# Projection phase: the path of the row modulation (matmul, evacuation, gate clamp, store) and the filling of the ones rows of the keys

A Trainium2 kernel in raw Bass, reviewed for correctness before it was run.

## The reference

~~~python
import numpy as np
import jax
import jax.numpy as jnp
def _softmax(x, axis=-1):
    return jax.nn.softmax(x, axis=axis)
def _gelu(x):
    return jax.nn.gelu(x, approximate=True)
def _silu(x):
    return jax.nn.silu(x)
def _sigmoid(x):
    return jax.nn.sigmoid(x)
def _layernorm(x, axis=-1, eps=1e-05):
    m = jnp.mean(x, axis=axis, keepdims=True)
    v = jnp.var(x, axis=axis, keepdims=True)
    return (x - m) / jnp.sqrt(v + eps)
def _scatter_add(tgt, idx, src, axis=0):
    return tgt.at[idx].add(src)
def _segment_sum(src, seg, n):
    return jax.ops.segment_sum(src, seg, n)
kernel_name = 'mk_adaln_d1_jaxref_r4_48d38d'
def setup_inputs(seed: int=0):
    np.random.seed(seed)
    _w = jnp.asarray
    def _L0_attn_setup():
        import jax, jax.numpy as jnp
        import numpy as np
        B, S, D_IN = (4, 512, 256)
        EMBED, HEADS = (256, 16)
        HEAD_DIM = EMBED // HEADS
        key = jax.random.key(seed)
        k1, k2, k3 = jax.random.split(key, 3)
        x = jax.random.normal(k1, (B, S, D_IN), dtype=jnp.float32)
        lim_qkv = float(np.sqrt(6.0 / (D_IN + 3 * EMBED)))
        lim_o = float(np.sqrt(6.0 / (EMBED + EMBED)))
        w_qkv = jax.random.uniform(k2, (3 * EMBED, D_IN), minval=-lim_qkv, maxval=lim_qkv, dtype=jnp.float32)
        b_qkv = jnp.zeros((3 * EMBED,), dtype=jnp.float32)
        w_o = jax.random.uniform(k3, (EMBED, EMBED), minval=-lim_o, maxval=lim_o, dtype=jnp.float32)
        b_o = jnp.zeros((EMBED,), dtype=jnp.float32)
        return {'x': x, 'w_qkv': w_qkv, 'b_qkv': b_qkv, 'w_o': w_o, 'b_o': b_o}
    _L0_attn_in = _L0_attn_setup()
    def _L0_ffn_setup():
        import jax, jax.numpy as jnp
        import numpy as np
        H = 256
        I = 128
        E = 32
        TOP_K = 6
        N_GROUP = 8
        TOPK_GROUP = 4
        SCALE = 2.5
        N_SHARED = 2
        SI = I * N_SHARED
        B, S = (2, 256)
        key = jax.random.key(seed)
        ks = jax.random.split(key, 8)
        x = jax.random.normal(ks[0], (B, S, H), jnp.float32)
        gate_weight = jax.random.normal(ks[1], (E, H), jnp.float32) * 0.02
        e_score_correction_bias = jax.random.normal(ks[2], (E,), jnp.float32) * 0.01
        experts_gate_up = jax.random.normal(ks[3], (E, 2 * I, H), jnp.float32) * 0.02
        experts_down = jax.random.normal(ks[4], (E, H, I), jnp.float32) * 0.02
        shared_gate_w = jax.random.normal(ks[5], (SI, H), jnp.float32) * 0.02
        shared_up_w = jax.random.normal(ks[6], (SI, H), jnp.float32) * 0.02
        shared_down_w = jax.random.normal(ks[7], (H, SI), jnp.float32) * 0.02
        return {'x': x, 'gate_weight': gate_weight, 'e_score_correction_bias': e_score_correction_bias, 'experts_gate_up': experts_gate_up, 'experts_down': experts_down, 'shared_gate_w': shared_gate_w, 'shared_up_w': shared_up_w, 'shared_down_w': shared_down_w}
    _L0_ffn_in = _L0_ffn_setup()
    _L0_c = _w((lambda *s: np.random.randn(*s).astype(np.float32) * 0.05)(4, 256))
    _L0_wmod = _w((lambda *s: np.random.randn(*s).astype(np.float32) * 0.05)(256, 6 * 256) * 256 ** (-0.5))
    _d = {'L0_attn_x': _L0_attn_in['x'], 'L0_attn_w_qkv': _L0_attn_in['w_qkv'], 'L0_attn_b_qkv': _L0_attn_in['b_qkv'], 'L0_attn_w_o': _L0_attn_in['w_o'], 'L0_attn_b_o': _L0_attn_in['b_o'], 'L0_ffn_gate_weight': _L0_ffn_in['gate_weight'], 'L0_ffn_e_score_correction_bias': _L0_ffn_in['e_score_correction_bias'], 'L0_ffn_experts_gate_up': _L0_ffn_in['experts_gate_up'], 'L0_ffn_experts_down': _L0_ffn_in['experts_down'], 'L0_ffn_shared_gate_w': _L0_ffn_in['shared_gate_w'], 'L0_ffn_shared_up_w': _L0_ffn_in['shared_up_w'], 'L0_ffn_shared_down_w': _L0_ffn_in['shared_down_w'], 'L0_c': _L0_c, 'L0_wmod': _L0_wmod}
    _x0 = _d['L0_attn_x']
    _d['L0_attn_x'] = jax.random.normal(jax.random.fold_in(jax.random.key(seed), 1), (4, 1024, 256), dtype=_x0.dtype)
    del _x0
    return _d
def reference(L0_attn_x, L0_attn_w_qkv, L0_attn_b_qkv, L0_attn_w_o, L0_attn_b_o, L0_ffn_gate_weight, L0_ffn_e_score_correction_bias, L0_ffn_experts_gate_up, L0_ffn_experts_down, L0_ffn_shared_gate_w, L0_ffn_shared_up_w, L0_ffn_shared_down_w, L0_c, L0_wmod):
    def _L0_attn_ref(x, w_qkv, b_qkv, w_o, b_o):
        import jax, jax.numpy as jnp
        import numpy as np
        B, S, D_IN = (4, 512, 256)
        EMBED, HEADS = (256, 16)
        HEAD_DIM = EMBED // HEADS
        b, s, _ = x.shape
        qkv = jnp.einsum('bsi,oi->bso', x, w_qkv) + b_qkv
        qkv = qkv.reshape(b, s, HEADS, 3 * HEAD_DIM).transpose(0, 2, 1, 3)
        q, k, v = jnp.split(qkv, 3, axis=-1)
        scale = 1.0 / jnp.sqrt(jnp.float32(HEAD_DIM))
        attn = jnp.einsum('bhqd,bhkd->bhqk', q, k) * scale
        attn = jax.nn.softmax(attn, axis=-1)
        vals = jnp.einsum('bhqk,bhkd->bhqd', attn, v)
        vals = vals.reshape(b, s, EMBED)
        out = jnp.einsum('bse,oe->bso', vals, w_o) + b_o
        return out
    def _L0_ffn_ref(x, gate_weight, e_score_correction_bias, experts_gate_up, experts_down, shared_gate_w, shared_up_w, shared_down_w):
        import jax, jax.numpy as jnp
        import numpy as np
        H = 256
        I = 128
        E = 32
        TOP_K = 6
        N_GROUP = 8
        TOPK_GROUP = 4
        SCALE = 2.5
        N_SHARED = 2
        SI = I * N_SHARED
        B, S = (2, 256)
        b, s, h = x.shape
        xf = x.reshape(-1, h)
        T = xf.shape[0]
        logits = xf.astype(jnp.float32) @ gate_weight.astype(jnp.float32).T
        scores = jax.nn.sigmoid(logits)
        sfc = scores + e_score_correction_bias[None, :]
        gs = E // N_GROUP
        group_scores = sfc.reshape(T, N_GROUP, gs).max(axis=-1)
        _, gidx = jax.lax.top_k(group_scores, TOPK_GROUP)
        gmask = jnp.zeros((T, N_GROUP), bool).at[jnp.arange(T)[:, None], gidx].set(True)
        smask = jnp.repeat(gmask, gs, axis=1)
        masked = jnp.where(smask, sfc, 0.0)
        _, topk_idx = jax.lax.top_k(masked, TOP_K)
        tw = jnp.take_along_axis(scores, topk_idx, axis=1)
        tw = tw / (tw.sum(-1, keepdims=True) + 1e-20)
        tw = (tw * SCALE).astype(xf.dtype)
        combine = jnp.zeros((T, E), xf.dtype).at[jnp.arange(T)[:, None], topk_idx].add(tw)
        def expert_step(acc, inp):
            gu, dn, c = inp
            g = xf @ gu[:I].T
            u = xf @ gu[I:].T
            o = jax.nn.silu(g) * u @ dn.T
            return (acc + c[:, None] * o, None)
        routed, _ = jax.lax.scan(expert_step, jnp.zeros_like(xf), (experts_gate_up, experts_down, combine.T))
        sh = jax.nn.silu(xf @ shared_gate_w.T) * (xf @ shared_up_w.T)
        shared_out = sh @ shared_down_w.T
        return (routed + shared_out).reshape(b, s, h)
    x = L0_attn_x
    mod = (_silu(L0_c) @ L0_wmod).reshape(L0_c.shape[0], 6, 1, -1)
    sa, ca, ga, sb, cb, gb = (mod[:, 0], mod[:, 1], mod[:, 2], mod[:, 3], mod[:, 4], mod[:, 5])
    ga = (2 * (ga >= 0) - 1) * jnp.maximum(jnp.abs(ga), 0.25)
    gb = (2 * (gb >= 0) - 1) * jnp.maximum(jnp.abs(gb), 0.25)
    h = _layernorm(x, axis=-1) * (1 + ca) + sa
    x = x + ga * _L0_attn_ref(h, L0_attn_w_qkv, L0_attn_b_qkv, L0_attn_w_o, L0_attn_b_o)
    h = _layernorm(x, axis=-1) * (1 + cb) + sb
    x = x + gb * _L0_ffn_ref(h, L0_ffn_gate_weight, L0_ffn_e_score_correction_bias, L0_ffn_experts_gate_up, L0_ffn_experts_down, L0_ffn_shared_gate_w, L0_ffn_shared_up_w, L0_ffn_shared_down_w)
    return x
_drawn_inputs = setup_inputs
def setup_inputs(seed=0):
    import zlib
    import numpy as np
    out = dict(_drawn_inputs(seed))
    spreads = {'L0_attn_b_qkv': (0.0, 0.312), 'L0_attn_b_o': (0.0, 0.314)}
    factors = {'L0_attn_w_qkv': 4.29,
     'L0_ffn_gate_weight': 8.0,
     'L0_ffn_e_score_correction_bias': 8.0,
     'L0_ffn_experts_gate_up': 8.0,
     'L0_ffn_experts_down': 8.0,
     'L0_ffn_shared_gate_w': 8.0,
     'L0_ffn_shared_up_w': 8.0,
     'L0_ffn_shared_down_w': 8.0}
    for name, (base, spread) in spreads.items():
        noise = np.random.default_rng([zlib.crc32(name.encode()), seed]).standard_normal(out[name].shape)
        drawn = base * np.exp(spread * noise) if base else spread * noise
        out[name] = jnp.asarray(drawn.astype(out[name].dtype))
    for name, factor in factors.items():
        out[name] = (out[name] * factor).astype(out[name].dtype)
    return out
~~~

## The kernel before

This version passed the check below.

Parts that the change does not touch are left out, as marked.

~~~python
import itertools
from contextlib import ExitStack
import concourse.bass as bass
from concourse import mybir
from concourse.alu_op_type import AluOpType as ALU
ACT = mybir.ActivationFunctionType
F32 = mybir.dt.float32
BF16 = mybir.dt.bfloat16
I32 = mybir.dt.int32
AX = mybir.AxisListType
P = 128
B, S, D = 4, 1024, 256
H, HD = 16, 16
T = B * S
KC = D // P
CH = 512
TPC = CH // P
CPB = S // CH
LN_EPS = 1e-5
HG = 4
NG = H // HG
KT = S // P
HALF = P // 2
TERMS = 3
QROWS = TERMS * HD
Q_PART = ((0, 0, 1), (0, 1, 2))
K_PART = ((0, 1, 0), (2, 1, 0))
HI, MID, LO = range(3)
E, TOPK = 32, 6
GROUPS, TOPG = 8, 4
EPG = E // GROUPS
INTER = 128
SHARED = 256
ROUTED_SCALE = 2.5
WORD = 4
EBITS = 5
TILES = (T * TOPK - E) // P + E
CAP = T + P
LIST_ROWS = E * CAP + E * P
TARGET = D + E
ROW = D + 2 * E
RES_ROWS = T * TOPK + 2 * E * P
QH = S // 512
STEPS = QH * KT
RING = 3
AHEAD = 3
LAST = B * CPB - 1
WINDOW = 2 * STEPS
DIVIDE = 5
VALUES = 38
PROJECT, TURN, GATE, PLACE = 11, 21, 23, 28
PORTIONS = (0, 11, 15, 19, 24)
KEYS = 8
LOWEST = -3.0e38
STRUCK = -3.2e38
FIRST_GUESS = 0x5F3759DF
ROUNDS = 3
CONSTS = 7 + WORD
VALS_LOADS = 2 * KC
QPART = S
GPART = 4 * QPART + KT * HG * 2 * HD
GU_PART = 10
DOWN_PART = 8
LATE = (3, 4, 5)
SURE = 136
class Env:
    pass
def wait(eng, sem, value):
    if not isinstance(value, int) or value > 0:
        eng.wait_ge(sem, value)
class Chain:
    def __init__(self, eng, sem, base=0):
        self.eng, self.sem, self.count, self.links = eng, sem, base, 0
    def link(self, instruction):
        instruction.then_inc(self.sem, 1)
        self.count = self.count + 1
        self.links += 1
        self.eng.wait_ge(self.sem, self.count)
    def then(self, instruction):
        instruction.then_inc(self.sem, 1)
        self.count = self.count + 1
    def ready(self):
        self.eng.wait_ge(self.sem, self.count)
def mean_and_variance(nc, chain, mean, var, diff, stats, varied):
    even, odd = stats[:, :, 1], stats[:, :, 4]
    nc.vector.tensor_tensor(mean, even, odd, ALU.add)
    nc.vector.tensor_tensor(diff, even, odd, ALU.subtract)
    chain.link(nc.vector.tensor_tensor(var, stats[:, :, 2], stats[:, :, 5], ALU.add))
    nc.vector.tensor_scalar(mean, mean, 0.5, None, ALU.mult)
    nc.vector.tensor_scalar(var, var, 1.0 / D, LN_EPS, ALU.mult, ALU.add)
    chain.link(nc.vector.tensor_tensor(diff, diff, diff, ALU.mult))
# ... lines 92 to 99 left out
LOADS = 2 * 2 * 2 * TERMS + 1
def load_group(sp, env, b, g, first=0, end=LOADS):
    n = 0
    for r in range(TERMS):
        for q_or_k, (rows, parts) in enumerate((((env.qa, env.qb), Q_PART), ((env.ka, env.kb), K_PART))):
            for x in range(2):
                for to, part in zip(rows, parts):
                    at = HALF * x + HD * r
                    of = ((g % 2) * HG + x * (HG // 2)) * HD
                    if first <= n < end:
                        sp.dma_start(
                            to[g][at:at + HD],
                            env.qk_parts[q_or_k, part[r], b, g // 2, of:of + HG // 2 * HD, :]
                            .rearrange("(h d) t -> d h t", d=HD)).then_inc(env.loaded[g], 16)
# ... lines 114 to 116 left out
def projection_phase(nc, env):
    NCH = B * CPB
    QKT = 2 * KC
    NARROW = 2 * D
    WIDE = 4 * D
    SHARE = 5
    with ExitStack() as ctx:
        def sb(name, shape, dt):
            return ctx.enter_context(nc.sbuf_tensor(name, shape, dt))
# ... lines 126 to 131 left out
        var = sb("var", [P, 2, TPC], F32)
        newton = sb("newton", [P, 2, TPC], F32)
        xhat = sb("xhat", [P, 2, TPC, D], F32)
        hT = sb("hT", [P, 2, KC, CH], F32)
        full = sb("full", [P, QKT, CH], F32)
        rest = sb("rest", [P, QKT, CH], F32)
        parts = sb("parts", [P, QKT, 3, CH], BF16)
        vst = sb("vst", [P, 2, TPC, H, 2 * HD], F32)
        cT = sb("cT", [P, KC, B], F32)
        scT = sb("scT", [P, KC, B], F32)
        wmod_c = sb("wmod_c", [P, KC, NARROW], F32)
        wmod_r = sb("wmod_r", [P, KC, WIDE], F32)
        mod_rows = sb("mod_rows", [B, 4, D], F32)
        gate_sign, gate_size = (
            env.wide[0:B, GPART * NG + 2 * D * n:GPART * NG + 2 * D * (n + 1)].rearrange("b (n d) -> b n d", n=2)
            for n in range(2))
        psT = ctx.enter_context(nc.psum_tensor("psT", [P, KC, CH], F32))
        psQK = ctx.enter_context(nc.psum_tensor("psQK", [P, QKT, CH], F32))
        psV = ctx.enter_context(nc.psum_tensor("psV", [P, 2, 2, D], F32))
        (varied, std_ok, normed, turned, modulated, qk_done, p0_ok, r_ok, p1_ok, p2_ok, v_done, v_ok, ones_ok,
         ch) = (env.sem("proj_" + n) for n in (
            "varied", "std_ok", "normed", "turned", "modulated", "qk_done", "p0_ok", "r_ok", "p1_ok",
            "p2_ok", "v_done", "v_ok", "ones_ok", "chain"))
        (c_in, wmod_c_in, wmod_r_in, wqkv_in, bqk_in, bv_in, zero, silu, chan, chan_ok, rows_done, rows_ok, gates,
         rows_out, modb_in) = (env.sem("mod_" + n) for n in (
            "c_in", "wmod_c_in", "wmod_r_in", "wqkv_in", "bqk_in", "bv_in", "zero", "silu", "chan", "chan_ok",
            "rows_done", "rows_ok", "gates", "rows_out", "modb_in"))
        wmod = env.wmod.rearrange("(k p) n -> p k n", p=P)
        x_in, v_stored = ([env.sem(f"proj_{n}{u}") for u in range(CPB)] for n in ("x_in", "v_stored"))
        qk_stored = [env.sem(f"proj_qk_stored{j}") for j in range(QKT)]
        x_d = env.x.rearrange("(c i p) d -> c p i d", i=TPC, p=P)
        def over_batches(eng, body):
            body(0, False)
            with eng.Fori(1, B - 1) as b:
                body(b, False)
            body(B - 1, True)
        block = ctx.enter_context(nc.Block())
        @block.sync
        def _(sp):
            def load(c, u):
                wait(sp, normed, c - 1)
                sp.dma_start(xin[:, u], x_d[c]).then_inc(x_in[u], 16)
            def store(c, b, u):
                for j in range(QKT):
                    sp.wait_ge(p2_ok, QKT * c + j + 1)
                    sp.dma_start(env.qk_parts[j // KC, :, b, j % KC, :, u * CH:(u + 1) * CH].rearrange("s p t -> p s t"),
                                 parts[:, j]).then_inc(qk_stored[j], 16)
                sp.wait_ge(v_ok, 2 * (c + 1))
                for g in range(NG):
                    sp.dma_start(env.v_d[b, g, :, u * TPC:(u + 1) * TPC],
                                 vst[:, u, :, g * HG:(g + 1) * HG, :].rearrange("p i h n -> p i (h n)")
                                 ).then_inc(v_stored[u], 16)
            def fetch_queries_keys(c):
                if c == CPB:
                    sp.wait_ge(env.key_ones, 2 * NG)
                    for j in range(QKT):
                        sp.wait_ge(qk_stored[j], 16 * CPB)
                    for u in range(CPB):
                        sp.wait_ge(v_stored[u], 16 * NG)
                load_group(sp, env, 0, 0, SHARE * (c - CPB), SHARE * (c - CPB + 1))
            sp.dma_start(cT[:], env.cT.rearrange("(k p) b -> p k b", p=P)).then_inc(c_in, 16)
            load(0, 0)
            sp.dma_start(env.wqkv[:], env.wqkvT.rearrange("s (k p) n -> p s k n", p=P)).then_inc(wqkv_in, 16)
            sp.dma_start(env.bqk[:], env.bqk_d).then_inc(bqk_in, 16)
            sp.dma_start(env.bv_bc[:], env.bv_d.to_broadcast([P, D])).then_inc(bv_in, 16)
            load(1, 1)
            for c in range(NCH):
                if c + 2 < NCH:
                    load(c + 2, c % CPB)
                store(c, c // CPB, c % CPB)
                if c >= CPB:
                    fetch_queries_keys(c)
            for j in range(QKT):
                sp.wait_ge(qk_stored[j], 16 * NCH)
            for u in range(CPB):
                sp.wait_ge(v_stored[u], 16 * NG * B)
        @block.gpsimd
        def _(pool):
            g = nc.gpsimd
            g.memset(env.ident[:], 0.0).then_inc(zero, 1)
            pool.wait_ge(zero, 1)
            g.affine_select(out=env.ident[:], in_=env.ident[:], compare_op=ALU.not_equal, fill=1.0, base=0,
                            pattern=[[-1, P]], channel_multiplier=1).then_inc(zero, 1)
            pool.wait_ge(zero, 2)
            for h in range(NG):
                for x in range(2):
                    at = HALF * x + HALF // 2
                    wait(pool, env.key_ones, 2 * h + x)
                    g.memset(env.ka[h][at:at + HALF // 2], 1.0).then_inc(env.key_ones, 1)
            pool.wait_ge(gates, 5)
            pool.dma_start(env.mod_d[:, :], mod_rows[:].rearrange("b k d -> b (k d)")).then_inc(rows_out, 16)
            pool.wait_ge(rows_out, 16)
            pool.dma_start(env.modb[:].rearrange("p b k d -> p (b k d)"),
                           env.mod_d.rearrange("b n -> (b n)").unsqueeze(0).to_broadcast([P, B * WIDE])
                           ).then_inc(modb_in, 16)
            pool.wait_ge(modb_in, 16)
        @block.vector
        def _(dve):
            LN_LINKS = 8
            def norm(c, b, u):
                chain = Chain(dve, ch, LN_LINKS * c)
                dve.wait_ge(x_in[u], 16 * (b + 1))
                for i in range(TPC):
                    ins = nc.vector.bn_stats(stats[:, u, i], xin[:, u, i])
# ... lines 236 to 240 left out
                for i in range(TPC):
                    ins = nc.vector.tensor_scalar(xhat[:, u, i], xin[:, u, i], mean[:, u, i:i + 1], rstd[:, u, i:i + 1],
                                                  ALU.subtract, ALU.mult)
                ins.then_inc(normed, 1)
            def split(c, j):
                dve.wait_ge(p0_ok, QKT * c + j + 1)
                nc.vector.tensor_tensor(rest[:, j], full[:, j], parts[:, j, HI], ALU.subtract).then_inc(r_ok, 1)
            def split_last(c, j):
                dve.wait_ge(p1_ok, QKT * c + j + 1)
                nc.vector.tensor_tensor(parts[:, j, LO], rest[:, j], parts[:, j, MID], ALU.subtract).then_inc(p2_ok, 1)
            def channel_modulation():
                dve.wait_ge(chan, 1)
                shift_scale = psQK[:, 0, 0:2 * KC * B].rearrange("p (n k b) -> p n k b", n=2, k=KC)
                nc.vector.tensor_copy(env.modc[:, 0], shift_scale[:, 0]).then_inc(chan_ok, 1)
                nc.vector.tensor_scalar(env.modc[:, 1], shift_scale[:, 1], 1.0, None, ALU.add).then_inc(chan_ok, 1)
            def rows_modulation():
                dve.wait_ge(rows_done, 1)
                nc.vector.tensor_copy(mod_rows[:].rearrange("b k d -> b (k d)"),
                                      psV[0:B].rearrange("b n i d -> b (n i d)")).then_inc(rows_ok, 1)
                dve.wait_ge(rows_ok, 1)
                gate = mod_rows[:, 0::3]
                half_sign, size = gate_sign, gate_size
                nc.vector.tensor_scalar(half_sign, gate, 0.0, 0.5, ALU.is_ge, ALU.subtract).then_inc(gates, 1)
                nc.vector.tensor_scalar(mod_rows[:, 2], mod_rows[:, 2], 1.0, None, ALU.add).then_inc(gates, 1)
                dve.wait_ge(gates, 2)
                nc.vector.scalar_tensor_tensor(out=size, in0=half_sign, scalar=2.0, in1=gate, op0=ALU.mult,
                                               op1=ALU.mult).then_inc(gates, 1)
                dve.wait_ge(gates, 3)
                nc.vector.tensor_scalar(size, size, 0.25, 2.0, ALU.max, ALU.mult).then_inc(gates, 1)
                dve.wait_ge(gates, 4)
                nc.vector.tensor_tensor(gate, half_sign, size, ALU.mult).then_inc(gates, 1)
            def values(c, b, u):
                if isinstance(c, int) and c == 0:
                    dve.wait_ge(bv_in, 16)
                for n in range(2):
                    dve.wait_ge(v_done, 2 * c + n + 1)
                    if n == 0:
                        wait(dve, v_stored[u], 16 * NG * b)
                    nc.vector.tensor_tensor(
                        vst[:, u, 2 * n:2 * n + 2, :, 0:HD], psV[:, n].rearrange("p i (h d) -> p i h d", h=H),
                        env.bv_bc[:].rearrange("p (h d) -> p h d", h=H).unsqueeze(1).to_broadcast([P, 2, H, HD]),
                        ALU.add).then_inc(v_ok, 1)
            def body(b, last):
                for u in range(CPB):
                    c = b * CPB + u
                    if not (last and u == CPB - 1):
                        norm(c + 1, b + (u + 1) // 2, (u + 1) % 2)
                    for j in range(QKT):
                        split(c, j)
                        if j:
                            split_last(c, j - 1)
                    split_last(c, QKT - 1)
                    values(c, b, u)
            nc.vector.memset(vst[:, :, :, :, HD:2 * HD], 1.0).then_inc(ones_ok, 1)
            dve.wait_ge(ones_ok, 1)
            norm(0, 0, 0)
            channel_modulation()
            rows_modulation()
            over_batches(dve, body)
        @block.scalar
        def _(act):
            def deviation(c, u):
                act.wait_ge(varied, c + 1)
                nc.scalar.activation(std[:, u], var[:, u], ACT.Sqrt).then_inc(std_ok, 1)
            def modulate(c, b, u):
                if isinstance(c, int) and c == 0:
                    act.wait_ge(chan_ok, 2)
                for k in range(KC):
                    act.wait_ge(turned, KC * c + k + 1)
                    if k == 0:
# ... lines 311 to 313 left out
            def evacuate(c, j):
                if isinstance(c, int) and c == 0 and j == 0:
                    act.wait_ge(bqk_in, 16)
                act.wait_ge(qk_done, QKT * c + j + 1)
# ... lines 318 to 321 left out
            def second(c, j):
                act.wait_ge(r_ok, QKT * c + j + 1)
                nc.scalar.activation(parts[:, j, MID], rest[:, j], ACT.Copy).then_inc(p1_ok, 1)
            def body(b, last):
                for u in range(CPB):
                    c = b * CPB + u
                    if not (last and u == CPB - 1):
                        deviation(c + 1, (u + 1) % 2)
                    for j in range(QKT):
                        evacuate(c, j)
                        if j:
                            second(c, j - 1)
                    second(c, QKT - 1)
                    if not (last and u == CPB - 1):
                        modulate(c + 1, b + (u + 1) // 2, (u + 1) % 2)
            act.dma_start(wmod_c[:], wmod[:, :, 0:NARROW]).then_inc(wmod_c_in, 16)
            act.dma_start(wmod_r[:], wmod[:, :, NARROW:NARROW + WIDE]).then_inc(wmod_r_in, 16)
            act.wait_ge(c_in, 16)
            nc.scalar.activation(scT[:], cT[:], ACT.Silu).then_inc(silu, 1)
            deviation(0, 0)
            modulate(0, 0, 0)
            over_batches(act, body)
        @block.tensor
        def _(pe):
            def turn(c, u):
                pe.wait_ge(normed, c + 1)
                wait(pe, modulated, KC * c)
                for k in range(KC):
                    for i in range(TPC):
                        mm = nc.tensor.transpose(psT[:, k, i * P:(i + 1) * P], xhat[:, u, i, k * P:(k + 1) * P],
                                                 env.ident[:])
                    mm.then_inc(turned, 1)
            def queries_keys(c, u):
                pe.wait_ge(modulated, KC * (c + 1))
                for j in range(QKT):
                    wait(pe, p0_ok, QKT * (c - 1) + j + 1)
                    if isinstance(c, int) and c == 0 and j == 0:
                        pe.wait_ge(wqkv_in, 16)
                    for k in range(KC):
                        mm = nc.tensor.matmul(psQK[:, j], env.wqkv[:, j // KC, k, (j % KC) * P:(j % KC) * P + P],
                                              hT[:, u, k], start=(k == 0), stop=(k == KC - 1))
                    mm.then_inc(qk_done, 1)
            def modulation():
                pe.wait_ge(silu, 1)
                pe.wait_ge(wmod_c_in, 16)
                for n in range(2):
                    for m in range(KC):
                        for k in range(KC):
                            at = (n * KC + m) * B
                            last = nc.tensor.matmul(psQK[:, 0, at:at + B],
                                                    wmod_c[:, k, n * D + m * P:n * D + m * P + P], scT[:, k],
                                                    start=(k == 0), stop=(k == KC - 1))
                last.then_inc(chan, 1)
                pe.wait_ge(wmod_r_in, 16)
                for n in range(2):
                    for k in range(KC):
                        last = nc.tensor.matmul(psV[0:B, n].rearrange("b i d -> b (i d)"), scT[:, k],
                                                wmod_r[:, k, n * 512:(n + 1) * 512], start=(k == 0),
                                                stop=(k == KC - 1))
                last.then_inc(rows_done, 1)
            def values(c, u):
                if isinstance(c, int) and c == 0:
                    pe.wait_ge(rows_ok, 1)
                for n in range(2):
                    wait(pe, v_ok, 2 * (c - 1) + n + 1)
                    for i in range(2):
                        for k in range(KC):
                            mm = nc.tensor.matmul(psV[:, n, i], hT[:, u, k, (2 * n + i) * P:(2 * n + i + 1) * P],
                                                  env.wqkv[:, 2, k, :], start=(k == 0), stop=(k == KC - 1))
                    mm.then_inc(v_done, 1)
            def body(b, last):
                for u in range(CPB):
                    c = b * CPB + u
                    queries_keys(c, u)
                    if not (last and u == CPB - 1):
                        turn(c + 1, (u + 1) % 2)
                    values(c, u)
            modulation()
            pe.wait_ge(zero, 2)
            turn(0, 0)
            over_batches(pe, body)
HOSTED = (PROJECT, PROJECT + 1, TURN, TURN + 1, GATE, PLACE)
class Ring:
    def __init__(self, pieces, total):
        self.bank, self.user_before = {}, {}
        users = []
        def take(user):
            self.bank[user] = len(users) % RING
            self.user_before[user] = users[-RING] if len(users) >= RING else None
            users.append(user)
        for n in range(pieces + 4 * AHEAD):
# ... lines 413 to 422 left out
def project_half(pe, env, c, half, to):
# ... lines 424 to 427 left out
    for i in range(TPC // 2):
        at = (half * TPC // 2 + i) * P
        for m in range(KC):
            mm = env.nc.tensor.matmul(out[:, i], env.vals[:, m, at:at + P], env.wo_g[:, m], start=(m == 0),
                                      stop=(m == KC - 1))
    mm.then_inc(env.projected, 1)
def turn_half(pe, env, c, k, to):
    if k == 0:
        pe.wait_ge(env.h2_ok, c + 1)
    for i in range(TPC):
        mm = env.nc.tensor.transpose(to[:, i * P:(i + 1) * P], env.rows_of(c)[:, i, k * P:(k + 1) * P], env.ident[:])
    mm.then_inc(env.turned, 1)
def gate(pe, env, c, to):
    pe.wait_ge(env.h2T_ok, KC * (c + 1))
    for i in range(TPC):
        for k in range(KC):
            mm = env.nc.tensor.matmul(to[:, i * E:(i + 1) * E], env.h2T_of(c)[:, k, i * P:(i + 1) * P], env.gate_w[:, k],
                                      start=(k == 0), stop=(k == KC - 1))
    mm.then_inc(env.gated, 1)
def place(pe, env, c, to):
    pe.wait_ge(env.sel_ok, c + 1)
    t_ = env.nc.tensor
    t_.matmul(to[:, 0:TPC * E], env.before[:], env.sel[:].rearrange("p i e -> p (i e)"), start=True, stop=False)
    for i in range(TPC - 1):
# ... lines 452 to 457 left out
def turned_out(act, env, c, k, of):
    act.wait_ge(env.turned, KC * c + k + 1)
    if k == 0:
        wait(act, env.h2T_out, 16 * min(c, LAST - 1))
    env.nc.scalar.activation(env.h2T_of(c)[:, k], of, ACT.Copy).then_inc(env.h2T_ok, 1)
def half_scores(act, env, c, of):
    act.wait_ge(env.gated, c + 1)
    wait(act, env.sc_ok, c)
    env.nc.scalar.activation(env.bent[:], of[:, 0:TPC * E], ACT.Tanh, scale=0.5).then_inc(env.bent_ok, 1)
def route_part(dve, env, chain, c, d, of):
# ... lines 468 to 476 left out
    def largest(of, width, top=env.top):
        for i in range(TPC):
            ins = v.max(top[:, i], of[:, i, 0:width])
        return ins
    def strike(of, keys, left):
# ... lines 482 to 489 left out
    elif d in (48, 52):
        half = (d - 48) // 4
        dve.wait_ge(env.projected, 2 * c + half + 1)
        dve.wait_ge(env.biased, c + 1)
        pair = slice(half * TPC // 2, (half + 1) * TPC // 2)
        v.tensor_tensor(env.x2[:, TPC * c + 2 * half:TPC * c + 2 * half + 2], of.rearrange("p (i d) -> p i d", i=2),
                        env.xin[:, pair], ALU.add).then_inc(env.x2_ok, 1)
# ... lines 497 to 506 left out
    elif d == 56:
        dve.wait_ge(env.stats_ok, TPC * (c + 1))
        even, odd = env.stats[:, :, 1], env.stats[:, :, 4]
        v.tensor_tensor(env.mean[:], even, odd, ALU.add)
        v.tensor_tensor(env.diff[:], even, odd, ALU.subtract)
        then(v.tensor_tensor(env.var[:], env.stats[:, :, 2], env.stats[:, :, 5], ALU.add))
    elif d == 57:
        ready()
        v.tensor_scalar(env.mean[:], env.mean[:], 0.5, None, ALU.mult)
        v.tensor_scalar(env.var[:], env.var[:], 1.0 / D, LN_EPS, ALU.mult, ALU.add)
        then(v.tensor_tensor(env.diff[:], env.diff[:], env.diff[:], ALU.mult))
# ... lines 518 to 521 left out
    elif d == 59:
        ready()
        v.tensor_scalar(env.minus_half[:], env.var[:], -0.5, None, ALU.mult)
        then(v.tensor_scalar(env.guess[:], env.var[:].bitcast(I32), 1, None, ALU.arith_shift_right))
    elif d == 60:
        ready()
# ... lines 528 to 551 left out
    elif d == 102:
        if c == LAST:
            ready()
        then(v.tensor_reduce(env.gmax[:, :, 0:GROUPS], env.sfc[:].rearrange("p i (g k) -> p i g k", g=GROUPS), AX.X, ALU.max))
    elif d == 103:
        ready()
# ... lines 558 to 592 left out
    elif d == 114:
        ready()
        then(v.tensor_scalar(env.wsum[:], env.wsum[:], 1e-20, None, ALU.add))
    elif d == 115:
        ready()
# ... lines 598 to 624 left out
    elif d == 120 and c == LAST:
        ready()
        v.tensor_scalar(env.slot6_of(c), env.top[:, :, 0:TOPK], -1.0, None, ALU.add).then_inc(env.routed, 1)
        then(v.tensor_scalar(env.tok6[:], env.tok6[:], float(TOPK * CH), None, ALU.add))
def attention_phase(nc, env, block):
    PIECES = HG * (S // P) * 2
    HALF_PIECES = PIECES // QH
    COLS = HG * KT // QH
    PAIRS = HG // 2
    NGR = B * NG
    ALL = STEPS * NGR
    with ExitStack() as ctx:
        def sb(name, shape, dt):
            return ctx.enter_context(nc.sbuf_tensor(name, shape, dt))
        qa, qb, ka, kb, va = env.qa, env.qb, env.ka, env.kb, env.va
        probs = env.wide[:, GPART * NG:].rearrange("p (n h q) -> p n h q", n=2, h=HG)
        o_sb = sb("o_sb", [P, HD, S // HD], F32)
        den = sb("den", [HG * HD, S // HD], F32)
# ... lines 643 to 647 left out
        psE = ctx.enter_context(nc.psum_tensor("psE", [P, 2, 2, 512], F32))
        psM = ctx.enter_context(nc.psum_tensor("psM", [P, RING, 512], F32))
        psO = ctx.enter_context(nc.psum_tensor("psO", [P, 512], F32))
        (scored, exp_ok, summed, piece_done, piece_read, max_ready, max_stored, max_there, o_read,
         o_stored, den_stored, den_in, divided, inv_stored, ch) = (
            env.sem("att_" + n) for n in ("scored", "exp_ok", "summed", "piece_done", "piece_read",
                                          "max_ready", "max_stored", "max_there", "o_read", "o_stored", "den_stored", "den_in", "divided", "inv_stored", "chain"))
        env.inv_stored = inv_stored
        env.exp_ok, env.summed, env.piece_read, env.o_read, env.o_stored = exp_ok, summed, piece_read, o_read, o_stored
        env.den_stored = den_stored
        loaded = env.loaded
        pads_built, spare_in, const_in = (env.sem("att_" + n) for n in ("pads_built", "spare_in", "const_in"))
        env.max_stored = max_stored
        env.const_in = const_in
# ... lines 662 to 673 left out
        def bank_of(*user):
            return psM[:, ring.bank[user]] if user in ring.bank else None
        def pieces_for(step):
            return divmod(4 * (step + AHEAD + KT), PIECES)
        @block.sync
        def _(sp):
            def store_max(k):
                at = COLS * (k % QH)
                sp.wait_ge(max_ready, k + 1)
                for n in range(P // 32):
                    sp.dma_start(env.max_d[at:at + COLS, n], neg_max_t[32 * n + at:32 * n + at + COLS, :]
                                 ).then_inc(max_stored, 16)
            def load_max(k):
# ... lines 687 to 689 left out
                for x in range(2):
                    at = HALF * x + QROWS
                    sp.dma_start(qa[g][at:at + 1, :, qh * S // QH:(qh + 1) * S // QH],
                                 env.max_d[qh * COLS + x * each:qh * COLS + (x + 1) * each]
# ... lines 694 to 697 left out
            def store(group):
                b, g = divmod(group, NG)
                sp.wait_ge(o_read, QH * (group + 1))
                for j in range(HG):
                    at = 2 * HD * j
                    sp.dma_start(env.den_d[b, g, j], o_sb[at + HD:at + HD + 1]).then_inc(den_stored, 16)
                for j in range(HG):
                    at = 2 * HD * j
# ... lines 706 to 715 left out
            def load_x(c):
                wait(sp, env.x2_ok, 2 * c)
                sp.dma_start(env.xin[:], x_d[c]).then_inc(env.x_in, 16)
            def load_values(c, to, of):
                b, u = divmod(c, CPB)
# ... lines 721 to 780 left out
        def _(pool):
# ... lines 782 to 800 left out
            def add_bias(c):
                pool.wait_ge(env.x_in, 16 * (c + 1))
                g.tensor_tensor(env.xin[:], env.xin[:], env.bo_g[:].unsqueeze(1).to_broadcast([P, TPC, D]), ALU.add
                                ).then_inc(env.biased, 1)
# ... lines 805 to 839 left out
            def weights_and_places(c):
# ... lines 841 to 849 left out
                pool.wait_ge(env.slot_ok, c + 1)
                g.tensor_scalar(env.slot6_of(c), env.places[:, :, 0:TOPK], -1.0, None, ALU.add).then_inc(env.slot_read, 1)
                pool.wait_ge(env.slot_read, c + 1)
            def normalise(c):
# ... lines 854 to 899 left out
        def _(dve):
# ... lines 901 to 904 left out
            def piece_maximum(group, n):
                dve.wait_ge(piece_done, PIECES * group + n + 1)
                x, h, qh, qt, kh = piece_at(n)
                v.tensor_reduce(piece_max[:, qh, (x * PAIRS + h) * KT // QH + qt, kh:kh + 1], bank_of("piece", PIECES * group + n),
                                AX.X, ALU.max, negate=True).then_inc(piece_read, 1)
            def finish(k):
                part = piece_max[:, k % QH]
# ... lines 912 to 948 left out
        def _(act):
            def copy_out(group, qh):
# ... lines 951 to 954 left out
                nc.scalar.activation(o_sb[:, :, qh * 32:(qh + 1) * 32], psO[:].rearrange("p (a r) -> p r a", r=HD),
                                     ACT.Copy).then_inc(o_read, 1)
            def beside(step, pair):
                c, w = chunk_at(step)
# ... lines 959 to 1067 left out
def scatter_chunk(nc, env, c, first=0, end=TPC * TOPK):
    for n in range(first, end):
        i, j = divmod(n, TOPK)
        nc.gpsimd.indirect_dma_start(
            env.lists[:, :], bass.IndirectOffsetOnAxis(ap=env.slot6_of(c)[:, i, j:j + 1], axis=0),
            env.rows_of(c)[:, i, :], None).then_inc(env.scattered[c % CPB], 16)
def closing_phase(nc, env, block):
    SC = SHARED // P
    BANKS = 3
    ORDER = (LAST - 1, *(c for c in range(LAST - 1) if c not in LATE), LAST)
    END = len(ORDER) - 1
    EARLY_LISTS = 8
    STEPS_ALL = STEPS * B * NG
    with ExitStack() as ctx:
        def sb(name, shape, dt=F32):
            return ctx.enter_context(nc.sbuf_tensor(name, shape, dt))
        def ps(name, shape, dt=F32):
            return ctx.enter_context(nc.psum_tensor(name, shape, dt))
# ... lines 1086 to 1165 left out
        def _(dve):
# ... lines 1167 to 1183 left out
            def add_shared(n):
# ... lines 1185 to 1187 left out
                v.tensor_tensor(x2, out_of(n), x2, ALU.add).then_inc(y_read, 1)
            def part(d, of=None):
                route_part(dve, env, steps, LAST, d, of)
            def normalise():
# ... lines 1192 to 1344 left out
def expert_phase(nc, env, block):
    DEEP = 8
    FIRST_PADS = 4
    PAD_ROUNDS = (E - FIRST_PADS) // 2
    BETWEEN = 2
    STEPS = TILES + 3
    with ExitStack() as ctx:
        def sb(name, shape, dt=F32):
            return ctx.enter_context(nc.sbuf_tensor(name, shape, dt))
# ... lines 1354 to 1364 left out
        psX, psGU, psA, psY = (ctx.enter_context(nc.psum_tensor(n, [P, 2, 512], F32)) for n in (
# ... lines 1366 to 1438 left out
        def _(pe):
            expert = experts(pe, carried=True)
            def body(t, u):
# ... lines 1442 to 1464 left out
                if exists(t - 2):
                    pe.wait_ge(act_ok, t - 1)
                    wait(pe, a_ok, t - 3)
                    nc.tensor.transpose(psA[:, u % 2, 0:P], act_e[:, u % 2], env.ident[:]).then_inc(a_done, 1)
                if exists(t - 3):
                    n = (u + 1) % 2
# ... lines 1471 to 1475 left out
            def wait_rows(eng, t, u):
                eng.wait_ge(rows_in[u], 16 * (t // DEEP + 1) if isinstance(t, int) else (t - u) * (16 // DEEP) + 16)
            pe.wait_ge(env.table_out, 16 * 2)
            pe.wait_ge(env.gu_in, 16 * NG)
# ... lines 1480 to 1482 left out
        def _(act):
            def body(t, u):
                if exists(t):
                    act.wait_ge(x_done, t + 1)
                    wait(act, gu_done, t - 1)
                    nc.scalar.activation(xT[:, u % 2], psX[:, u % 2, 0:D], ACT.Copy).then_inc(x_ok, 1)
                if exists(t - 1):
                    n = (u + 1) % 2
# ... lines 1491 to 1495 left out
        def _(dve):
            expert = experts(dve)
            def body(t, u):
# ... lines 1499 to 1515 left out
                if exists(t - 3):
# ... lines 1517 to 1519 left out
                    nc.vector.tensor_scalar(y[:, n], psY[:, (u + 1) % 2, 0:D], pair[:, n, 0:1].bitcast(F32), None,
                                            ALU.mult).then_inc(y_ok, 1)
            def wait_round(eng, sem, t, u):
                wait(eng, sem, 16 * (t // DEEP) if isinstance(t, int) else (t - u) * (16 // DEEP))
            dve.wait_ge(env.table_out, 16 * 2)
            over_steps(dve, body)
# ... lines 1526 to 1553 left out
def combine_phase(nc, env, block):
    WIDE = 2
    NCH = T // P // WIDE
    BUFS = 4
    SUMS = 2
    SC = SHARED // P
    BANKS = 3
    late = [c * CH // P // WIDE + i for c in LATE for i in range(TPC // WIDE)]
    order = [*(c for c in range(NCH) if c not in late), *late]
    with ExitStack() as ctx:
        def sb(name, shape, dt=F32):
            return ctx.enter_context(nc.sbuf_tensor(name, shape, dt))
# ... lines 1566 to 1572 left out
        psS = ctx.enter_context(nc.psum_tensor("co_psS", [P, SUMS, WIDE, D], F32))
# ... lines 1574 to 1576 left out
        psGU = ctx.enter_context(nc.psum_tensor("late_psGU", [P, BANKS, CH], F32))
        psL = ctx.enter_context(nc.psum_tensor("late_psX", [P, TPC, D], F32))
# ... lines 1579 to 1722 left out
def declare(nc, env, ctx):
    def sb(name, shape, dt):
        return ctx.enter_context(nc.sbuf_tensor(name, shape, dt))
    def dram(name, shape, dt):
        return nc.dram_tensor(name, shape, dt).ap()
    env.sem = lambda name: ctx.enter_context(nc.semaphore(name))
# ... lines 1729 to 1748 left out
def declare_projection(nc, env, ctx):
    env.wqkv = ctx.enter_context(nc.sbuf_tensor("wqkv", [P, 3, KC, D], F32))
    env.bqk = ctx.enter_context(nc.sbuf_tensor("bqk", [P, 2, KC], F32))
    env.bv_bc = ctx.enter_context(nc.sbuf_tensor("bv_bc", [P, D], F32))
def declare_routing(nc, env, ctx):
    def sb(name, shape, dt=F32):
        return ctx.enter_context(nc.sbuf_tensor(name, shape, dt))
# ... lines 1756 to 1808 left out
def declare_closing(nc, env, ctx):
    env.wsd_g = [env.wo, ctx.enter_context(nc.sbuf_tensor("wsd_g", [P, KC, D], F32))]
# ... lines 1811 to 1823 left out
def layout(given):
    import numpy as np
    D_ = given["L0_attn_x"].shape[-1]
# ... lines 1827 to 1845 left out
def kernel(**inputs):
# ... lines 1847 to 1851 left out
    aps = {name: nc.dram_tensor(f"in_{name}_dram", a.shape, mybir.dt.from_np(a.dtype), kind="ExternalInput").ap()
# ... lines 1853 to 1858 left out
    env.out = nc.dram_tensor("out_0_dram", (T, D), F32, kind="ExternalOutput").ap()
# ... lines 1860 to 1864 left out
~~~

## The change

The change takes the row modulation off the head of the projection phase. Its matmuls now run after the first chunk's query and key matmuls, with each of the four rows in its own 32-partition quadrant. ScalarE evacuates them and GpSimd clamps the gates, so VectorE no longer does this work before its main loop. GpSimd sets one block of ones and SP copies rows of it by DMA into the other places, in place of eight memsets. The start-up loads are reordered so that the first chunk of `x` arrives before the large weights.

~~~diff
--- before.py
+++ after.py
@@ -140,23 +140,21 @@
         cT = sb("cT", [P, KC, B], F32)
         scT = sb("scT", [P, KC, B], F32)
         wmod_c = sb("wmod_c", [P, KC, NARROW], F32)
         wmod_r = sb("wmod_r", [P, KC, WIDE], F32)
-        mod_rows = sb("mod_rows", [B, 4, D], F32)
-        gate_sign, gate_size = (
-            env.wide[0:B, GPART * NG + 2 * D * n:GPART * NG + 2 * D * (n + 1)].rearrange("b (n d) -> b n d", n=2)
-            for n in range(2))
+        mod_rows, gate_sign, gate_size = (env.wide[:, GPART * NG + D * n:GPART * NG + D * (n + 1)] for n in range(3))
+        row_of = [slice(P // 4 * n, P // 4 * n + B) for n in range(4)]
         psT = ctx.enter_context(nc.psum_tensor("psT", [P, KC, CH], F32))
         psQK = ctx.enter_context(nc.psum_tensor("psQK", [P, QKT, CH], F32))
         psV = ctx.enter_context(nc.psum_tensor("psV", [P, 2, 2, D], F32))
         (varied, std_ok, normed, turned, modulated, qk_done, p0_ok, r_ok, p1_ok, p2_ok, v_done, v_ok, ones_ok,
          ch) = (env.sem("proj_" + n) for n in (
             "varied", "std_ok", "normed", "turned", "modulated", "qk_done", "p0_ok", "r_ok", "p1_ok",
             "p2_ok", "v_done", "v_ok", "ones_ok", "chain"))
         (c_in, wmod_c_in, wmod_r_in, wqkv_in, bqk_in, bv_in, zero, silu, chan, chan_ok, rows_done, rows_ok, gates,
-         rows_out, modb_in) = (env.sem("mod_" + n) for n in (
+         rows_out, modb_in, ones_in) = (env.sem("mod_" + n) for n in (
             "c_in", "wmod_c_in", "wmod_r_in", "wqkv_in", "bqk_in", "bv_in", "zero", "silu", "chan", "chan_ok",
-            "rows_done", "rows_ok", "gates", "rows_out", "modb_in"))
+            "rows_done", "rows_ok", "gates", "rows_out", "modb_in", "ones_in"))
         wmod = env.wmod.rearrange("(k p) n -> p k n", p=P)
         x_in, v_stored = ([env.sem(f"proj_{n}{u}") for u in range(CPB)] for n in ("x_in", "v_stored"))
         qk_stored = [env.sem(f"proj_qk_stored{j}") for j in range(QKT)]
         x_d = env.x.rearrange("(c i p) d -> c p i d", i=TPC, p=P)
@@ -182,20 +180,27 @@
                                  vst[:, u, :, g * HG:(g + 1) * HG, :].rearrange("p i h n -> p i (h n)")
                                  ).then_inc(v_stored[u], 16)
             def fetch_queries_keys(c):
                 if c == CPB:
-                    sp.wait_ge(env.key_ones, 2 * NG)
+                    sp.wait_ge(ones_in, 16 * NG)
                     for j in range(QKT):
                         sp.wait_ge(qk_stored[j], 16 * CPB)
                     for u in range(CPB):
                         sp.wait_ge(v_stored[u], 16 * NG)
                 load_group(sp, env, 0, 0, SHARE * (c - CPB), SHARE * (c - CPB + 1))
+            load(0, 0)
             sp.dma_start(cT[:], env.cT.rearrange("(k p) b -> p k b", p=P)).then_inc(c_in, 16)
-            load(0, 0)
+            sp.wait_ge(x_in[0], 16)
             sp.dma_start(env.wqkv[:], env.wqkvT.rearrange("s (k p) n -> p s k n", p=P)).then_inc(wqkv_in, 16)
             sp.dma_start(env.bqk[:], env.bqk_d).then_inc(bqk_in, 16)
             sp.dma_start(env.bv_bc[:], env.bv_d.to_broadcast([P, D])).then_inc(bv_in, 16)
             load(1, 1)
+            sp.dma_start(wmod_r[:], wmod[:, :, NARROW:NARROW + WIDE]).then_inc(wmod_r_in, 16)
+            at = QROWS
+            sp.wait_ge(env.key_ones, 1)
+            sp.dma_start(env.ka[0][HALF + at:HALF + at + 1], env.ka[0][at + 8:at + 9]).then_inc(ones_in, 16)
+            for h in range(1, NG):
+                sp.dma_start(env.ka[h][at:at + HALF + 1:HALF], env.ka[0][at + 8:at + 10]).then_inc(ones_in, 16)
             for c in range(NCH):
                 if c + 2 < NCH:
                     load(c + 2, c % CPB)
                 store(c, c // CPB, c % CPB)
@@ -212,16 +217,23 @@
             pool.wait_ge(zero, 1)
             g.affine_select(out=env.ident[:], in_=env.ident[:], compare_op=ALU.not_equal, fill=1.0, base=0,
                             pattern=[[-1, P]], channel_multiplier=1).then_inc(zero, 1)
             pool.wait_ge(zero, 2)
-            for h in range(NG):
-                for x in range(2):
-                    at = HALF * x + HALF // 2
-                    wait(pool, env.key_ones, 2 * h + x)
-                    g.memset(env.ka[h][at:at + HALF // 2], 1.0).then_inc(env.key_ones, 1)
-            pool.wait_ge(gates, 5)
-            pool.dma_start(env.mod_d[:, :], mod_rows[:].rearrange("b k d -> b (k d)")).then_inc(rows_out, 16)
-            pool.wait_ge(rows_out, 16)
+            g.memset(env.ka[0][HALF // 2:HALF], 1.0).then_inc(env.key_ones, 1)
+            def gate_of(n):
+                gate, half_sign, size = mod_rows[row_of[n]], gate_sign[row_of[n]], gate_size[row_of[n]]
+                chain.link(g.tensor_scalar(half_sign, gate, 0.0, 0.5, ALU.is_ge, ALU.subtract))
+                chain.link(g.tensor_tensor(size, half_sign, gate, ALU.mult))
+                chain.link(g.tensor_scalar(size, size, 4.0, 0.5, ALU.mult, ALU.max))
+                chain.link(g.tensor_tensor(gate, half_sign, size, ALU.mult))
+            chain = Chain(pool, gates)
+            pool.wait_ge(rows_ok, 4)
+            chain.link(g.tensor_scalar(mod_rows[row_of[2]], mod_rows[row_of[2]], 1.0, None, ALU.add))
+            gate_of(0)
+            gate_of(3)
+            for n in range(4):
+                pool.dma_start(env.mod_d[:, D * n:D * (n + 1)], mod_rows[row_of[n]]).then_inc(rows_out, 16)
+            pool.wait_ge(rows_out, 16 * 4)
             pool.dma_start(env.modb[:].rearrange("p b k d -> p (b k d)"),
                            env.mod_d.rearrange("b n -> (b n)").unsqueeze(0).to_broadcast([P, B * WIDE])
                            ).then_inc(modb_in, 16)
             pool.wait_ge(modb_in, 16)
@@ -252,24 +264,8 @@
                 dve.wait_ge(chan, 1)
                 shift_scale = psQK[:, 0, 0:2 * KC * B].rearrange("p (n k b) -> p n k b", n=2, k=KC)
                 nc.vector.tensor_copy(env.modc[:, 0], shift_scale[:, 0]).then_inc(chan_ok, 1)
                 nc.vector.tensor_scalar(env.modc[:, 1], shift_scale[:, 1], 1.0, None, ALU.add).then_inc(chan_ok, 1)
-            def rows_modulation():
-                dve.wait_ge(rows_done, 1)
-                nc.vector.tensor_copy(mod_rows[:].rearrange("b k d -> b (k d)"),
-                                      psV[0:B].rearrange("b n i d -> b (n i d)")).then_inc(rows_ok, 1)
-                dve.wait_ge(rows_ok, 1)
-                gate = mod_rows[:, 0::3]
-                half_sign, size = gate_sign, gate_size
-                nc.vector.tensor_scalar(half_sign, gate, 0.0, 0.5, ALU.is_ge, ALU.subtract).then_inc(gates, 1)
-                nc.vector.tensor_scalar(mod_rows[:, 2], mod_rows[:, 2], 1.0, None, ALU.add).then_inc(gates, 1)
-                dve.wait_ge(gates, 2)
-                nc.vector.scalar_tensor_tensor(out=size, in0=half_sign, scalar=2.0, in1=gate, op0=ALU.mult,
-                                               op1=ALU.mult).then_inc(gates, 1)
-                dve.wait_ge(gates, 3)
-                nc.vector.tensor_scalar(size, size, 0.25, 2.0, ALU.max, ALU.mult).then_inc(gates, 1)
-                dve.wait_ge(gates, 4)
-                nc.vector.tensor_tensor(gate, half_sign, size, ALU.mult).then_inc(gates, 1)
             def values(c, b, u):
                 if isinstance(c, int) and c == 0:
                     dve.wait_ge(bv_in, 16)
                 for n in range(2):
@@ -294,9 +290,8 @@
             nc.vector.memset(vst[:, :, :, :, HD:2 * HD], 1.0).then_inc(ones_ok, 1)
             dve.wait_ge(ones_ok, 1)
             norm(0, 0, 0)
             channel_modulation()
-            rows_modulation()
             over_batches(dve, body)
         @block.scalar
         def _(act):
             def deviation(c, u):
@@ -331,12 +326,17 @@
                         evacuate(c, j)
                         if j:
                             second(c, j - 1)
                     second(c, QKT - 1)
+                    if isinstance(c, int) and c == 0:
+                        rows_modulation()
                     if not (last and u == CPB - 1):
                         modulate(c + 1, b + (u + 1) // 2, (u + 1) % 2)
+            def rows_modulation():
+                act.wait_ge(rows_done, 1)
+                for n in range(4):
+                    nc.scalar.activation(mod_rows[row_of[n]], psV[row_of[n], 1, 0], ACT.Copy).then_inc(rows_ok, 1)
             act.dma_start(wmod_c[:], wmod[:, :, 0:NARROW]).then_inc(wmod_c_in, 16)
-            act.dma_start(wmod_r[:], wmod[:, :, NARROW:NARROW + WIDE]).then_inc(wmod_r_in, 16)
             act.wait_ge(c_in, 16)
             nc.scalar.activation(scT[:], cT[:], ACT.Silu).then_inc(silu, 1)
             deviation(0, 0)
             modulate(0, 0, 0)
@@ -371,19 +371,19 @@
                             last = nc.tensor.matmul(psQK[:, 0, at:at + B],
                                                     wmod_c[:, k, n * D + m * P:n * D + m * P + P], scT[:, k],
                                                     start=(k == 0), stop=(k == KC - 1))
                 last.then_inc(chan, 1)
+            def rows_modulation():
                 pe.wait_ge(wmod_r_in, 16)
-                for n in range(2):
+                for n in range(4):
                     for k in range(KC):
-                        last = nc.tensor.matmul(psV[0:B, n].rearrange("b i d -> b (i d)"), scT[:, k],
-                                                wmod_r[:, k, n * 512:(n + 1) * 512], start=(k == 0),
-                                                stop=(k == KC - 1))
+                        last = nc.tensor.matmul(psV[row_of[n], 1, 0], scT[:, k], wmod_r[:, k, n * D:(n + 1) * D],
+                                                start=(k == 0), stop=(k == KC - 1))
                 last.then_inc(rows_done, 1)
             def values(c, u):
-                if isinstance(c, int) and c == 0:
-                    pe.wait_ge(rows_ok, 1)
                 for n in range(2):
+                    if isinstance(c, int) and c == 0 and n == 1:
+                        pe.wait_ge(rows_ok, 4)
                     wait(pe, v_ok, 2 * (c - 1) + n + 1)
                     for i in range(2):
                         for k in range(KC):
                             mm = nc.tensor.matmul(psV[:, n, i], hT[:, u, k, (2 * n + i) * P:(2 * n + i + 1) * P],
@@ -392,8 +392,10 @@
             def body(b, last):
                 for u in range(CPB):
                     c = b * CPB + u
                     queries_keys(c, u)
+                    if isinstance(c, int) and c == 0:
+                        rows_modulation()
                     if not (last and u == CPB - 1):
                         turn(c + 1, (u + 1) % 2)
                     values(c, u)
             modulation()
~~~

## The check

The check is the build for the chip, then a run in the instruction-level simulator with its race detector on. The run must end, and the outputs must be finite and agree with the reference within bounds. The ways it can end:

A. it passes
B. a data race: two accesses to the same memory (SBUF, PSUM or DRAM) that nothing orders, a PSUM bank conflict among them
C. a semaphore race: a wait that different increments can meet, or an increment or clear that is not ordered with a wait and can change what the wait sees
D. deadlock or hang: instructions wait on each other for ever, whether the build finds the cycle, the simulator stops, or the run times out
E. NaN or inf turns up in an output or on the way
F. wrong values: finite, but they differ from the reference by more than the check allows
G. a read of memory that was never written or still holds another tile's data, or an access out of bounds
H. the build refuses the kernel: no space, an operand or instruction that the hardware rules do not allow, or a check of the builder such as low-precision accumulation
I. the chip stops the program with an error

## The review, before the run

**PSUM, `psV[:, 1]`.** `psV` is [128, 2, 2, 256] F32, so index 1 is a whole 2 KiB bank. The row matmuls write partitions 0–3, 32–35, 64–67 and 96–99 of its first 256 columns. Each row is a closed pair (`start=(k == 0)`, `stop=(k == KC - 1)`) in its own quadrant. By the Trainium skill's PSUM page, `first_mm` clears bits, not data, over bank × written quadrants, so no row disturbs another.

ScalarE reads after `act.wait_ge(rows_done, 1)`, and that increment sits on the last of the eight matmuls. PE overwrites the bank only in `values(0, 0)` with `n == 1`, after `pe.wait_ge(rows_ok, 4)`. `n == 0` uses the other bank, so it may run beside ScalarE's reads. ScalarE reads only the four written partitions of each quadrant.

**Column position.** Outputs start at 0, 32, 64 and 96 with K=128 and M=4. The attention output appears to use the same positions: `at = 2 * HD * j` for four heads in `psO`. Legal.

**Deadlock at c = 0.**
- PE: `queries_keys(0)`, rows, `turn(1)`, `values(0)`.
- ScalarE: `deviation(1)`, four evacuations, rows, `modulate(1)`.
- VectorE: `norm(1)`, splits, `values(0)`.

The rows wait on PE needs only `wmod_r_in`, which SP issues before its chunk loop. `turn(1)` needs `normed >= 2` and `modulated >= 2`, both produced without the rows. ScalarE reaches the rows after `second(0, 3)`, which needs only VectorE's splits. No cycle. `isinstance(c, int) and c == 0` is met once per engine, outside the `Fori`.

**Semaphore counts.**
- `rows_ok`: 4 increments; PE and GpSimd wait for 4.
- `gates`: 1 + 4 + 4 links from base 0, each waited.
- `rows_out`: 4 DMAs, wait 64.
- `ones_in`: 1 + 3 DMAs, wait `16 * NG` = 64.
- `key_ones`: one increment, wait 1; the old `2 * NG` wait shown is replaced. A leftover wait in omitted code would hang, but the block's end already orders the attention phase.
- SP's `x_in[0]` wait of 16 precedes the second load on that semaphore.

**`env.wide` reuse.** The three tiles take 768 words from `GPART * NG`, inside the range the old gate scratch used. The early query, key and value loads stay below that offset. Probabilities are written there only in the next phase, and GpSimd waits for `rows_out` and `modb_in` before leaving. `GPART` counts 32-bit words (two bf16 rows of 1024 make `QPART` = 1024), so F32 is the right dtype.

**Gate arithmetic.** `half_sign` is ±0.5, `size` becomes |g|/2 and then max(2|g|, 0.5). The product is ±max(|g|, 0.25), with +0.25 at zero, as in the reference. Row 2 gets +1; rows 0 and 3 are the gates. `mod_d[:, D*n:D*(n+1)]` keeps the old column order. `scalar_tensor_tensor` is replaced by plain `tensor_scalar` and `tensor_tensor` on GpSimd, all in SBUF and on matching partitions.

**Ones rows.** The memset covers `ka[0]` partitions 32–63. SP waits for it, then copies row 56 to row 112. For the other groups it copies rows 56–57 to 48 and 112: `48:113:64` has exactly two members. Key loads write only rows 0–47 and 64–111, so sources and results survive. SP's `key_ones` wait also precedes the load over rows 32–47.

Rows 49–63 and 113–127 of most `ka` are now never written. The visible code never fills those rows of `qa` either, and only one maximum row is loaded at `HALF * x + QROWS`. The contraction must therefore stop at 49 rows, or the earlier version would already have read NaN.

**Least trusted place.** `env.ka[h][at:at + HALF + 1:HALF]` steps 64 partitions in a DMA destination. The skill's SBUF page requires a one-row step of compute engines. For DMA it requires that partitions come from dim 0, which holds here. GpSimd's acceptance of `is_ge` and `max`, and one more semaphore, are smaller doubts.

A 82%, B 3%, C 2%, D 3%, E 1%, F 2%, G 2%, H 4%, I 1%.

Forecast: A

## The result

The version passed the check. It also gave the right result on a Trainium2 chip.

## Which parts matter

Each of these was run through the same check:

- the change without its part at lines 192 to 198 (from `sp.dma_start(cT[:], env.cT.rearrange("(k p) b -> p k b", p=P)).then_in`) of the kernel before: deadlocked ("DeadlockException: Deadlock detected! / simulate(): machine quiescent with 65 timeline(s) still parked — deadlock: /   core 0 I-222: parked on SemWait { wait: SyncWait { sync_type: semaphore, id: 130, ant_name: Some("mod_rows_ok"), wait_mode: sem_ge_imm, wait_value: Some(4), wait_reg: None }, receive_overhead_ns: 35 }")
- the change without its part at lines 216 to 271 (from `for h in range(NG):`) of the kernel before: was refused by the build ("ValueError: Input dims and shape must have the same length. input_dims = [["b"], ["k"], ["d"]], input_shape = [128, 256] /   line 1872, in kernel: build(nc, env, ctx) /   line 1826, in build: projection_phase(nc, env)")
- the change without its part at lines 375 to 396 (from `pe.wait_ge(wmod_r_in, 16)`) of the kernel before: read memory that it had not written, or went out of bounds ("RuntimeError: Attempt to read data for psum tensor psV (id: 3) accessed memory that's uninitialized")

## Why

The version passed the check. Three runs with a part left out show how the changed pieces depend on each other. The rest below is read from the code.

**PSUM placement.** `row_of` puts the four rows at partitions 0, 32, 64 and 96 of bank `psV[:, 1]`, and PE and ScalarE both address `psV[row_of[n], 1, 0]`. With PE's part left out, the old matmuls wrote only `psV[0:B, n]`, which is partitions 0–3 of both banks. The run ended with "Attempt to read data for psum tensor psV (id: 3) accessed memory that's uninitialized". By the code, `row_of[0]` had been written, and `row_of[1]`, partitions 32–35, is the first read that had not.

The four `start` and `stop` pairs share a bank but not a quadrant. The Trainium skill's PSUM page says that `first_mm` clears bits per bank and written quadrant, and leaves the data. The pairs are also issued one after another, each closed by its `stop` before the next one's `start`.

**PSUM reuse.** `last.then_inc(rows_done, 1)` follows the eighth matmul, and ScalarE waits for it. PE writes bank 1 again only after `pe.wait_ge(rows_ok, 4)`, placed at `n == 1`. The `n == 0` values use bank 0 and need no wait for the rows. Waiting for 1 instead of 4 would let PE write the bank while ScalarE still read it (not run).

**The moved load.** In code order, SP now issues `wmod_r` before its chunk loop. PE waits `pe.wait_ge(wmod_r_in, 16)` after `queries_keys(0, 0)`. ScalarE waits for `rows_done` after `second(0, 3)`, and GpSimd waits `pool.wait_ge(rows_ok, 4)` after its memset.

With SP's part left out, no engine loaded `wmod_r`, because ScalarE's own load had been removed. The same part holds the copies of the ones rows, so `ones_in` would have stayed at 0 too; by the code SP stops earlier, at its `v_ok` wait in `store(0, 0, 0)`. GpSimd waits for ScalarE, ScalarE for PE, and PE for a DMA that nobody issues. The tool names one of 65 parked timelines, waiting on `mod_rows_ok` for 4. By the code that is GpSimd, since PE stops before its own `rows_ok` wait. In the full version the load is unconditional, and no producer of `normed` or `modulated` for `turn(1, 1)` needs the rows, so no cycle forms.

**Layout of the rows.** `mod_rows` is now a [128, 256] slice of `env.wide`. With the old GpSimd and VectorE code kept, the build refused `"b k d -> b (k d)"` on shape [128, 256]. The four stores to `env.mod_d[:, D * n:D * (n + 1)]` restore the old column order, and `rows_out` reaches 64 before the broadcast load.

**Gate values.** `half_sign` is ±0.5. `size` is |g|/2, then max(2|g|, 0.5), and the product is ±max(|g|, 0.25). Each step is a `chain.link`, so the next one waits for it. Leaving the maximum at 0.25 would have set the floor to 0.125 (not run).

**Ones rows.** `g.memset(env.ka[0][HALF // 2:HALF], 1.0)` fills rows 32–63. SP waits for `key_ones` before copying rows 56–57, and for `ones_in` at 64 (1 + 3 DMAs) before the key loads. Those loads write rows 0–47 and 64–111. Keeping the old wait of `2 * NG` would ask for 8 where one increment now comes (not run).

**Not settled.** No run isolates the gate arithmetic, the ones rows or the reordering of `x` and `wqkv`. That rows 49–63 and 113–127 of most `ka` need not be filled by this phase follows only from the pass, because the attention matmuls are left out above.

## On a chip

A simulator pass is not a chip run; the Trainium skill's PSUM page says data and written-bits persist from earlier kernels, and that a collision raises an error on the chip. Here the kernel also gave the right result on a Trainium2 chip. How many runs that was, and after which kernels, is not shown.

## The review in hindsight

The forecast of A was right. Two steps carried it. One was the quadrant placement together with `pe.wait_ge(rows_ok, 4)` before bank 1 is written again. The other was the walk over PE, ScalarE and VectorE at c = 0, which found that nothing needed for `turn(1, 1)` depends on the rows. The review also tied the `wmod_r_in` wait to SP's load, and the run without SP's part deadlocked, by the code, behind that load.

One step was thinner than it reads: "The contraction must therefore stop at 49 rows, or the earlier version would already have read NaN." It assumes that no omitted line fills rows 49–63 of `qa` or reads those rows of `ka`. In the earlier version those `ka` rows were set to 1.0, so the earlier pass alone does not prove that they are unused; the argument rests on `qa` being unfilled too. The pass agrees with the conclusion, but the lines that would show it are left out above.

The least trusted place, the 64-partition step in a DMA destination, was sensibly chosen and argued from dim 0. The run bore it out.

## What to carry to other kernels

When work moves between engines, list each DMA that was removed and find the line that issues it now: the run without SP's part parked engines several waits away from the missing transfer. When a PSUM result is laid out anew, check that writer and reader name the same partitions and bank, since an unmatched reader can meet memory that the kernel never wrote. When a bank is shared by an early result and a later loop, check that a wait for the full count of the early result's reads stands before the loop's first write to that bank.
